# A change to a kernel

A Trainium2 kernel in Tile for eight cores. Each change is traced through the code before it is run; then its result is given, and at the end why.

## The inputs

From the reference program:

~~~python
kernel_name = 'mk_sandwich_d2_jaxref_r8_bdbc2e'
~~~

The reference program's inputs, by name, type and shape, before any split over the cores:

~~~text
L0_attn_hidden_states: bfloat16 [16, 256, 128]
L0_attn_Wq: bfloat16 [128, 128]
L0_attn_bq: bfloat16 [128]
L0_attn_Wk: bfloat16 [128, 128]
L0_attn_bk: bfloat16 [128]
L0_attn_Wv: bfloat16 [128, 128]
L0_attn_bv: bfloat16 [128]
L0_attn_Wo: bfloat16 [128, 128]
L0_attn_bo: bfloat16 [128]
L0_attn_ln_w: bfloat16 [128]
L0_attn_ln_b: bfloat16 [128]
L0_ffn_shared_w1: bfloat16 [512, 128]
L0_ffn_shared_w2: bfloat16 [128, 512]
L0_ffn_experts_w1: bfloat16 [8, 512, 128]
L0_ffn_experts_w2: bfloat16 [8, 128, 512]
L0_ffn_gate_w: bfloat16 [8, 128]
L1_attn_w_v: bfloat16 [128, 128]
L1_attn_b_v: bfloat16 [128]
L1_attn_w_wqk: bfloat16 [128, 256]
L1_attn_b_wqk: bfloat16 [256]
L1_attn_w_qk: bfloat16 [128, 256]
L1_attn_b_qk: bfloat16 [256]
L1_attn_w_out: bfloat16 [128, 128]
L1_attn_b_out: bfloat16 [128]
L1_attn_w_pos_embedding: bfloat16 [127]
L1_attn_pos_embedding: bfloat16 [511]
L1_ffn_Wr: bfloat16 [128, 16]
L1_ffn_Wg: bfloat16 [16, 128, 64]
L1_ffn_Wu: bfloat16 [16, 128, 64]
L1_ffn_Wd: bfloat16 [16, 64, 128]
L1_ffn_Sg: bfloat16 [128, 128]
L1_ffn_Su: bfloat16 [128, 128]
L1_ffn_Sd: bfloat16 [128, 128]
~~~

## The kernel

This version passes the check below. Lines that stand in the diff are not repeated here, as marked.

~~~python
# ... lines 1 to 7 stand in the diff
OP = mybir.AluOpType
AX = mybir.AxisListType
PSUM = bass.MemoryType.PSUM
EPS = 1e-5
NB = 2
S = 256
D = 128
NH = 16
# ... lines 16 to 123 stand in the diff
        self.rz = t([128, NB, 4, 32], F32, "rz")
        self.x1 = [t([128, 2, D], F32, f"xres{b}") for b in range(NB)]
# ... lines 126 to 135 stand in the diff
    def prep_w(self, e):
# ... lines 137 to 145 stand in the diff
        nc, wp = self.nc, self.wp
        st = wp.tile([128, n, 6], F32, name="bnst", tag=tag + "st")
        mv = wp.tile([128, n, 2], F32, name="bnmv", tag=tag + "mv")
        for i in range(n):
            nc.vector.bn_stats(st[:, i], y[:, i])
        for i in range(n):
            nc.vector.bn_aggr(mv[:, i], st[:, i])
        return mv
    def rstd(self, mv, tag):
        nc, wp = self.nc, self.wp
# ... lines 156 to 162 stand in the diff
        mv = self.stats(y, 2, "a")
        rs = self.rstd(mv, "a")
        t = wp.tile([128, 2, D], F32, name="lnt", tag="lnt")
        for i in range(2):
            nc.vector.tensor_scalar(t[:, i], y[:, i], mv[:, i, 0:1], rs[:, i:i + 1], OP.subtract, OP.mult)
        nc.vector.tensor_tensor(self.x1[b][:], t[:], x_in, OP.add)
    def ln(self, b):
        nc, wp = self.nc, self.wp
        mv = self.stats(self.x1[b], 2, "b")
        return mv, self.rstd(mv, "b")
# ... lines 173 to 197 stand in the diff
        nc.vector.reciprocal(rz, av[:, :, :, HD])
        nc.vector.tensor_tensor(out, av[:, :, :, 0:HD], rz.unsqueeze(3).broadcast_to([128, 2, NH, HD]), OP.mult)
    def transpose2(self, src, dst, tag):
# ... lines 201 to 207 stand in the diff
        T = 4
        x = self.x_bf[:].rearrange("p b i d -> p (b i) d")
        st = wp.tile([128, T, 6], F32, name="st0", bufs=1)
# ... lines 211 to 219 stand in the diff
        for b in range(NB):
            bs = slice(2 * b, 2 * b + 2)
            for i in (2 * b, 2 * b + 1):
                nc.vector.bn_stats(st[:, i], x[:, i])
                nc.vector.bn_aggr(mv[:, i], st[:, i])
            nc.scalar.activation(sd[:, 0, bs], mv[:, bs, 1], ACT.Sqrt, bias=bia[:, 0:1])
            nc.scalar.activation(sd[:, 1, bs], mv[:, bs, 1], ACT.Sqrt, bias=bia[:, 1:2], scale=1.0 + EPS)
            nc.vector.reciprocal(rs[:, :, bs], sd[:, :, bs])
            for i in (2 * b, 2 * b + 1):
# ... lines 229 to 235 stand in the diff
            qk = wp.tile([128, 2, 2 * D], BF, name="qk0")
            pss = []
# ... lines 238 to 244 stand in the diff
                nc.vector.reduce_sum(ss[:, i], sq[:].rearrange("p (h d) -> p h d", d=HD), axis=AX.X)
            nrm = wp.tile([128, 2, 32], F32, name="nrm0")
            nc.scalar.activation(nrm[:], ss[:], ACT.Sqrt)
            rn = wp.tile([128, 2, 32], F32, name="rn0")
            nc.vector.tensor_scalar(nrm[:], nrm[:], 1e-12, None, OP.max)
            nc.vector.reciprocal(rn[:], nrm[:])
            for i in range(2):
                nc.vector.tensor_tensor(qk[:, i].rearrange("p (h d) -> p h d", d=HD), pss[i][:, 0:2 * D].rearrange("p (h d) -> p h d", d=HD),
                                        rn[:, i].unsqueeze(2).broadcast_to([128, 32, HD]), OP.mult)
                nc.vector.tensor_copy(self.v1[0][b][:, i, :, 0:HD], pss[i][:, 2 * D:].rearrange("p (h d) -> p h d", d=HD))
# ... lines 255 to 269 stand in the diff
        av = self.attend(b, self.qT0[b], self.kz0[b], self.v1[0][b], 0)
        st = wp.tile([128, 2, NH, HD], BF, name="state", tag="state")
        self.normalise(av, self.rz[:, b, 0].rearrange("p (q h) -> p q h", q=2), st[:])
        sT = wp.tile([128, S], BF, name="stateT", tag="stateT")
        self.transpose2(st[:].rearrange("p q h d -> p q (h d)"), sT[:], "s")
        self.qT0[b] = sT
    def l0_step2(self, b):
        nc, wp = self.nc, self.wp
        av = self.attend(b, self.qT0[b], self.kz0[b], self.v1[0][b], 1)
        st = wp.tile([128, 2, NH, HD], BF, name="state2", tag="state")
        self.normalise(av, self.rz[:, b, 1].rearrange("p (q h) -> p q h", q=2), st[:])
        sT = wp.tile([128, S], BF, name="stateT2", tag="stateT")
        self.transpose2(st[:].rearrange("p q h d -> p q (h d)"), sT[:], "s")
        ops = self.pp.tile([128, 2, D], F32, name="ops", tag="ps")
        for i in range(2):
            nc.tensor.matmul(ops[:, i], sT[:, i * 128:(i + 1) * 128], self.wo[:], start=True, stop=True)
# ... lines 286 to 327 stand in the diff
        g2 = wp.tile([128, 2, 2], F32, name="g2", tag="g2")
        G = wp.tile([128, 2, 8], F32, name="G", tag="G")
        tmp = wp.tile([128, 2, 8], F32, name="Gt", tag="Gt")
        for i in range(2):
            nc.vector.max(m8[:, i], lg[:, i])
        nc.vector.tensor_tensor(dd[:], m8[:, :, 0], m8[:, :, 1], OP.subtract)
        th = wp.tile([128, 2], F32, name="th", tag="th")
        nc.scalar.activation(th[:], dd[:], ACT.Tanh, scale=0.5)
        nc.vector.tensor_scalar(g2[:, :, 0], th[:], 0.5, 0.5, OP.mult, OP.add)
        nc.vector.tensor_scalar(g2[:, :, 1], th[:], -0.5, 0.5, OP.mult, OP.add)
        for i in range(2):
# ... lines 339 to 351 stand in the diff
                    nc.tensor.matmul(yp[:, i], hs[:, c, i * 128:(i + 1) * 128], self.w2t[e][:, c], start=(c == 0), stop=(c == 3))
            if e == 8:
                nc.vector.tensor_copy(acc[:], yp[:])
# ... lines 355 to 386 stand in the diff
                for j in range(4):
                    for gg in range(2):
                        for hf in range(2):
                            r = slice(32 * (2 * gp + gg), 32 * (2 * gp + gg) + 32)
# ... lines 391 to 429 stand in the diff
        th = wp.tile([128, 2, 16], F32, name="th16", tag="th16")
        zs = wp.tile([128, 2], F32, name="zs", tag="zs")
        C = self.Cpad[b]
        for i in range(2):
            nc.vector.max(m8[:, i], lg[:, i])
        nc.vector.tensor_scalar(nm[:], m8[:, :, 0], -0.5, None, OP.mult)
        for i in range(2):
            nc.scalar.activation(th[:, i], lg[:, i], ACT.Tanh, bias=nm[:, i:i + 1], scale=0.5)
        nc.vector.tensor_scalar(th[:], th[:], -0.5, 0.5, OP.mult, OP.add)
        nc.vector.reciprocal(th[:], th[:])
        nc.vector.tensor_scalar(th[:], th[:], -1.0, None, OP.add)
        nc.vector.reduce_sum(zs[:], th[:], axis=AX.X)
        nc.vector.reciprocal(zs[:], zs[:])
        for i in range(2):
            nc.vector.tensor_scalar(lg[:, i], lg[:, i], m8[:, i, 1:2], zs[:, i:i + 1], OP.is_ge, OP.mult)
        nc.vector.tensor_tensor(C[:, :, 0:16], th[:], lg[:], OP.mult)
        CT = wp.tile([128, S], BF, name="CT", tag="CT")
        self.transpose2(C, CT[:], "c")
        Cb = wp.tile([128, 8, S], BF, name="Cb", tag="Cb")
        for q in range(4):
            ps = self.pp.tile([128, 2, S], F32, name="cbps", tag="ps")
# ... lines 451 to 464 stand in the diff
                nc.vector.tensor_tensor(h[:, c0:c1], gu[:, 1, 0:n], sg[:, 0:n], OP.mult)
            else:
                uc = wp.tile([128, 2, S], BF, name="uc", tag="uc", bufs=3)
                nc.vector.tensor_tensor(uc[:], gu[:, 1], Cb[:, c0:c1], OP.mult)
                nc.vector.tensor_tensor(h[:, c0:c1], uc[:], sg[:], OP.mult)
        for i in range(2):
            for c in range(9):
                nc.tensor.matmul(yp[:, i], h[:, c, i * 128:(i + 1) * 128], self.wd[:, c], start=(c == 0), stop=(c == 8))
        mv = self.stats(yp, 2, "a")
        rs = self.rstd(mv, "a")
        t = wp.tile([128, 2, D], F32, name="lnt2", tag="lnt")
        for i in range(2):
            nc.vector.tensor_scalar(t[:, i], yp[:, i], mv[:, i, 0:1], rs[:, i:i + 1], OP.subtract, OP.mult)
        nc.vector.tensor_tensor(mine, t[:], self.x1[b][:], OP.add)
def kernel(tc, ins, outs):
    nc = tc.nc
    out = outs[0]
    net = Net(tc, ins, outs)
# ... lines 483 to 508 stand in the diff
~~~

## The check

Each version is built for the chip and then run in the instruction-level simulator with its race detector on. The run must end, and the outputs must be finite and agree with the reference within bounds. A version can fail by a data race, a semaphore race, a deadlock, NaN or inf, wrong values, a read of memory that it has not written, or a refusal by the build. The simulator fills memory that was never written with NaN and refuses most reads of bytes that still belong to an earlier tile. Tile gives a tile its slot at its first write; tiles of one tag take their slots in the order in which the code first writes them, while other ready work may be reordered; a deadlock over slots is found when the kernel is built.

## Change 1, to the kernel above

~~~diff
--- before.py
+++ after.py
@@ -1,7 +1,7 @@
+import numpy as np
 import concourse.bass as bass
 import concourse.tile as tile
 from concourse import mybir
-from concourse.masks import make_identity
 F32 = mybir.dt.float32
 BF = mybir.dt.bfloat16
 ACT = mybir.ActivationFunctionType
@@ -16,108 +16,116 @@
 HD = 8
 def input_shard_spec():
     return {"L0_attn_hidden_states": (("core_a", "core_b", "hbm"), None, None)}
+def const_table():
+    p = np.arange(128)
+    bf = np.zeros((128, 384), np.float32)
+    bf[p, p] = 1.0
+    bf[0, 128:256] = 1.0
+    bf[p, 256 + 127 - p] = 1.0
+    words = (bf.view(np.uint32) >> 16).astype(np.uint16).view(np.float32)
+    rest = np.zeros((128, 8), np.float32)
+    rest[p, (p // HD) % 4] = 1.0
+    rest[:, 4:6] = -0.5
+    rest[:, 6] = EPS
+    rest[:, 7] = EPS * EPS
+    return np.concatenate([words, rest], axis=1)
 class Net:
     def __init__(self, tc, ins, outs):
         self.tc, self.nc, self.outs = tc, tc.nc, outs
+        self.xT, self.G, self.Cb, self.qk1 = [None] * NB, [None] * NB, [None] * NB, [None] * NB
         self.ins = {k: v[tuple(slice(None) for _ in v.shape)] for k, v in ins.items()}
     def load(self, cp):
         nc, ins = self.nc, self.ins
         t = lambda shape, dt, name: cp.tile(shape, dt, name=name)
+        sync, act, gp = nc.sync, nc.scalar, nc.gpsimd
         self.x_bf = t([128, NB, 2, D], BF, "x_bf")
         xin = ins["L0_attn_hidden_states"]
-        for b in range(NB):
-            nc.sync.dma_start(out=self.x_bf[:, b], in_=xin[b].rearrange("(i p) d -> p i d", p=128))
+        sync.dma_start(out=self.x_bf[:, 0], in_=xin[0].rearrange("(p i) d -> p i d", i=2))
         self.wqkv = t([128, 3, D], BF, "wqkv")
-        for i, n in enumerate(("Wq", "Wk", "Wv")):
-            nc.scalar.dma_start(out=self.wqkv[:, i], in_=ins["L0_attn_" + n][:, :])
+        self.cst = t([128, 200], F32, "cst")
+        act.dma_start(out=self.cst[:], in_=nc.inline_tensor(const_table(), name="const_table")[:, :])
+        self.lnwb = t([128, 2], BF, "lnwb")
         self.bqkv = t([128, 3 * D], BF, "bqkv")
         nc.vector.memset(self.bqkv[:], 0.0)
+        gp.dma_start(out=self.lnwb[:, 0:1], in_=ins["L0_attn_ln_w"].unsqueeze(1))
+        gp.dma_start(out=self.lnwb[:, 1:2], in_=ins["L0_attn_ln_b"].unsqueeze(1))
+        for i, n in enumerate(("Wq", "Wk", "Wv")):
+            (act, sync, act)[i].dma_start(out=self.wqkv[:, i], in_=ins["L0_attn_" + n][:, :])
+        sync.dma_start(out=self.x_bf[:, 1], in_=xin[1].rearrange("(p i) d -> p i d", i=2))
         for i, n in enumerate(("bq", "bk", "bv")):
-            nc.gpsimd.dma_start(out=self.bqkv[0:1, i * D:(i + 1) * D], in_=ins["L0_attn_" + n].unsqueeze(0))
-        self.lnwb = t([128, 2], BF, "lnwb")
-        for i, n in enumerate(("ln_w", "ln_b")):
-            nc.sync.dma_start(out=self.lnwb[:, i:i + 1], in_=ins["L0_attn_" + n].unsqueeze(1))
-        self.identf = t([128, 128], F32, "identf")
-        make_identity(nc, self.identf[:])
-        self.ident = t([128, 128], BF, "ident")
-        nc.vector.tensor_copy(self.ident[:], self.identf[:])
-        self.row0 = t([128, 128], BF, "row0")
-        nc.vector.memset(self.row0[:], 0.0)
-        nc.vector.memset(self.row0[0:1, :], 1.0)
-        self.maskf = t([128, 4], F32, "maskf")
-        nc.vector.reduce_sum(self.maskf[:], self.identf[:].rearrange("p (g j d) -> p j g d", g=4, j=4), axis=AX.XY)
+            sync.dma_start(out=self.bqkv[0:1, i * D:(i + 1) * D], in_=ins["L0_attn_" + n].unsqueeze(0))
+        cb = self.cst[:].bitcast(BF)
+        self.ident, self.row0, self.flip = cb[:, 0:128], cb[:, 128:256], cb[:, 256:384]
+        self.maskf = self.cst[:, 192:196]
+        self.nhalf = self.cst[:, 196:198]
+        self.epsc = self.cst[:, 198:200]
         self.selm = t([128, 4, S], BF, "selm")
-        nc.vector.tensor_copy(self.selm[:], self.maskf[:].unsqueeze(2).broadcast_to([128, 4, S]))
-        self.selc = t([128, 8, 128], BF, "selc")
-        nc.vector.tensor_copy(self.selc[:].rearrange("p c (a f) -> p (c a) f", a=2), self.identf[:, 0:16].unsqueeze(2).broadcast_to([128, 16, 64]))
-        self.Cpad = [t([128, 2, 128], BF, f"Cpad{b}") for b in range(NB)]
-        for b in range(NB):
-            nc.gpsimd.memset(self.Cpad[b][:], 0.0)
-        self.nhalf = t([128, 2], F32, "nhalf")
-        nc.vector.memset(self.nhalf[:], -0.5)
+        gp.tensor_copy(self.selm[:], self.maskf.unsqueeze(2).broadcast_to([128, 4, S]))
         self.v1 = []
         for layer in range(2):
             row = []
             for b in range(NB):
                 v = t([128, 2, NH, HD + 1], BF, f"v1_{layer}_{b}")
-                nc.gpsimd.memset(v[:], 1.0)
+                gp.memset(v[:], 1.0)
                 row.append(v)
             self.v1.append(row)
+        self.vlh = [t([128, 2, NH, 2, HD + 1], BF, f"vlh{b}") for b in range(NB)]
+        self.Cpad = [t([128, 2, 128], BF, f"Cpad{b}") for b in range(NB)]
         self.lnwbf = t([128, 2], F32, "lnwbf")
         nc.vector.tensor_copy(self.lnwbf[:], self.lnwb[:])
+        self.bo = t([128, D], BF, "bo")
+        sync.dma_start(out=self.bo[:], in_=ins["L0_attn_bo"].partition_broadcast(128))
         self.wo = t([128, D], BF, "wo")
-        nc.sync.dma_start(out=self.wo[:], in_=ins["L0_attn_Wo"][:, :])
-        self.bo = t([128, D], BF, "bo")
-        nc.gpsimd.dma_start(out=self.bo[:], in_=ins["L0_attn_bo"].partition_broadcast(128))
-        self.gw = t([128, D], BF, "gw")
-        nc.vector.memset(self.gw[:], 0.0)
-        nc.sync.dma_start(out=self.gw[0:8, :], in_=ins["L0_ffn_gate_w"][:, :])
+        sync.dma_start(out=self.wo[:], in_=ins["L0_attn_Wo"][:, :])
         self.w1n = t([128, 9, 4, D], BF, "w1n")
         self.w2n = t([128, 9, 512], BF, "w2n")
-        nc.sync.dma_start(out=self.w1n[:, 8], in_=ins["L0_ffn_shared_w1"].rearrange("(p c) d -> p c d", c=4))
-        nc.sync.dma_start(out=self.w2n[:, 8], in_=ins["L0_ffn_shared_w2"][:, :])
+        sync.dma_start(out=self.w1n[:, 8], in_=ins["L0_ffn_shared_w1"].rearrange("(p c) d -> p c d", c=4))
+        sync.dma_start(out=self.w2n[:, 8], in_=ins["L0_ffn_shared_w2"][:, :])
         for h in range(2):
             es = slice(4 * h, 4 * h + 4)
-            nc.sync.dma_start(out=self.w1n[:, es], in_=ins["L0_ffn_experts_w1"][es].rearrange("e (p c) d -> p e c d", c=4))
-            nc.sync.dma_start(out=self.w2n[:, es], in_=ins["L0_ffn_experts_w2"][es].rearrange("e d h -> d e h"))
+            sync.dma_start(out=self.w1n[:, es], in_=ins["L0_ffn_experts_w1"][es].rearrange("e (p c) d -> p e c d", c=4))
+            sync.dma_start(out=self.w2n[:, es], in_=ins["L0_ffn_experts_w2"][es].rearrange("e d h -> d e h"))
+        self.gw = t([128, D], BF, "gw")
+        gp.memset(self.gw[:], 0.0)
+        sync.dma_start(out=self.gw[0:8, :], in_=ins["L0_ffn_gate_w"][:, :])
+        for b in range(NB):
+            gp.memset(self.vlh[b][:], 0.0)
+            gp.memset(self.Cpad[b][:], 0.0)
+        self.selc = t([128, 8, 128], BF, "selc")
+        gp.tensor_copy(self.selc[:].rearrange("p c (a f) -> p (c a) f", a=2), self.ident[:, 0:16].unsqueeze(2).broadcast_to([128, 16, 64]))
         self.wv1 = t([128, D], BF, "wv1")
-        nc.sync.dma_start(out=self.wv1[:], in_=ins["L1_attn_w_v"][:, :])
+        sync.dma_start(out=self.wv1[:], in_=ins["L1_attn_w_v"][:, :])
         self.wwqk = t([128, 2 * D], BF, "wwqk")
-        nc.sync.dma_start(out=self.wwqk[:], in_=ins["L1_attn_w_wqk"][:, :])
+        sync.dma_start(out=self.wwqk[:], in_=ins["L1_attn_w_wqk"][:, :])
         self.wgqk = t([128, 2 * D], BF, "wgqk")
-        nc.sync.dma_start(out=self.wgqk[:], in_=ins["L1_attn_w_qk"][:, :])
+        sync.dma_start(out=self.wgqk[:], in_=ins["L1_attn_w_qk"][:, :])
         self.wout = t([128, D], BF, "wout")
-        nc.sync.dma_start(out=self.wout[:], in_=ins["L1_attn_w_out"][:, :])
+        sync.dma_start(out=self.wout[:], in_=ins["L1_attn_w_out"][:, :])
         self.b1v = t([128, D], BF, "b1v")
-        nc.gpsimd.dma_start(out=self.b1v[:], in_=ins["L1_attn_b_v"].partition_broadcast(128))
+        sync.dma_start(out=self.b1v[:], in_=ins["L1_attn_b_v"].partition_broadcast(128))
         self.b1o = t([128, D], BF, "b1o")
-        nc.gpsimd.dma_start(out=self.b1o[:], in_=ins["L1_attn_b_out"].partition_broadcast(128))
+        sync.dma_start(out=self.b1o[:], in_=ins["L1_attn_b_out"].partition_broadcast(128))
         bq4 = t([128, 8], BF, "bq4")
-        nc.gpsimd.dma_start(out=bq4[:, 0:2], in_=ins["L1_attn_b_wqk"].rearrange("(i p) -> p i", p=128))
-        nc.gpsimd.dma_start(out=bq4[:, 2:4], in_=ins["L1_attn_b_qk"].rearrange("(i p) -> p i", p=128))
-        nc.gpsimd.dma_start(out=bq4[:, 4:6], in_=ins["L1_attn_pos_embedding"][0:256].rearrange("(i p) -> p i", p=128))
+        sync.dma_start(out=bq4[:, 0:2], in_=ins["L1_attn_b_wqk"].rearrange("(i p) -> p i", p=128))
+        sync.dma_start(out=bq4[:, 2:4], in_=ins["L1_attn_b_qk"].rearrange("(i p) -> p i", p=128))
+        sync.dma_start(out=bq4[:, 4:6], in_=ins["L1_attn_pos_embedding"][0:256].rearrange("(i p) -> p i", p=128))
         for h in range(2):
-            nc.gpsimd.dma_start(out=bq4[h * 64:(h + 1) * 64, 6:7], in_=ins["L1_attn_w_pos_embedding"][0:64].unsqueeze(1))
+            sync.dma_start(out=bq4[h * 64:(h + 1) * 64, 6:7], in_=ins["L1_attn_w_pos_embedding"][0:64].unsqueeze(1))
         self.bq4r = bq4
         self.bq4 = t([128, 4], F32, "bq4f")
-        nc.vector.tensor_copy(self.bq4[:], bq4[:, 0:4])
-        self.flip = t([128, 128], BF, "flip")
-        nc.gpsimd.memset(self.flip[:], 0.0)
-        nc.gpsimd.affine_select(out=self.flip[:], in_=self.flip[:], compare_op=OP.not_equal, fill=1.0,
-                                base=-127, pattern=[[1, 128]], channel_multiplier=1)
         self.posb = t([128, 3], F32, "posb")
         self.wr = t([128, 16], BF, "wr")
-        nc.sync.dma_start(out=self.wr[:], in_=ins["L1_ffn_Wr"][:, :])
+        sync.dma_start(out=self.wr[:], in_=ins["L1_ffn_Wr"][:, :])
         self.wg = t([128, 18, 64], BF, "wg")
         self.wu = t([128, 18, 64], BF, "wu")
         self.wd = t([128, 9, D], BF, "wd")
         for w, n, s in ((self.wg, "Wg", "Sg"), (self.wu, "Wu", "Su")):
-            nc.sync.dma_start(out=w[:, 16:18].rearrange("p a f -> p (a f)"), in_=ins["L1_ffn_" + s][:, :])
-            nc.sync.dma_start(out=w[:, 0:16], in_=ins["L1_ffn_" + n].rearrange("e d f -> d e f"))
-        nc.sync.dma_start(out=self.wd[:, 8], in_=ins["L1_ffn_Sd"][:, :])
+            sync.dma_start(out=w[:, 16:18].rearrange("p a f -> p (a f)"), in_=ins["L1_ffn_" + s][:, :])
+            sync.dma_start(out=w[:, 0:16], in_=ins["L1_ffn_" + n].rearrange("e d f -> d e f"))
+        sync.dma_start(out=self.wd[:, 8], in_=ins["L1_ffn_Sd"][:, :])
         for h in range(2):
-            nc.sync.dma_start(out=self.wd[h * 64:(h + 1) * 64, 0:8],
-                              in_=ins["L1_ffn_Wd"].rearrange("(c two) f d -> two f c d", two=2)[h])
+            sync.dma_start(out=self.wd[h * 64:(h + 1) * 64, 0:8],
+                           in_=ins["L1_ffn_Wd"].rearrange("(c two) f d -> two f c d", two=2)[h])
         self.w1t = [t([128, 4, 128], BF, f"w1t{e}") for e in range(9)]
         self.w2t = [t([128, 4, 128], BF, f"w2t{e}") for e in range(9)]
         self.gwt = t([128, 8], BF, "gwt")
@@ -126,10 +134,11 @@
     def prep_small(self):
         nc = self.nc
         ps = self.pp.tile([128, 128], BF, name="prep_ps", tag="ps")
-        nc.tensor.transpose(ps[:], self.gw[:], self.ident[:])
+        nc.tensor.transpose(ps[:], self.gw[:], self.ident)
         nc.vector.tensor_copy(self.gwt[:], ps[:, 0:8])
         pf = self.pp.tile([128, 4], F32, name="flip_ps", tag="ps")
-        nc.tensor.matmul(pf[:, 0:3], self.flip[:], self.bq4r[:, 4:7], start=True, stop=True)
+        nc.tensor.matmul(pf[:, 0:3], self.flip, self.bq4r[:, 4:7], start=True, stop=True)
+        nc.vector.tensor_copy(self.bq4[:], self.bq4r[:, 0:4])
         nc.vector.tensor_copy(self.posb[:, 0:1], pf[:, 1:2])
         nc.vector.tensor_copy(self.posb[:, 1:2], pf[:, 0:1])
         nc.vector.tensor_copy(self.posb[:, 2:3], pf[:, 2:3])
@@ -137,9 +146,9 @@
         nc = self.nc
         ps = self.pp.tile([128, 2, 4, 128], BF, name="prepw_ps", tag="ps")
         for c in range(4):
-            nc.tensor.transpose(ps[:, 0, c], self.w1n[:, e, c], self.ident[:])
+            nc.tensor.transpose(ps[:, 0, c], self.w1n[:, e, c], self.ident)
         for c in range(4):
-            nc.tensor.transpose(ps[:, 1, c], self.w2n[:, e].rearrange("p (q c) -> p c q", c=4)[:, c], self.ident[:])
+            nc.tensor.transpose(ps[:, 1, c], self.w2n[:, e].rearrange("p (q c) -> p c q", c=4)[:, c], self.ident)
         nc.vector.tensor_copy(self.w1t[e][:], ps[:, 0])
         nc.vector.tensor_copy(self.w2t[e][:], ps[:, 1])
     def stats(self, y, n, tag):
@@ -156,7 +165,7 @@
         ve = wp.tile([128, 2], F32, name="ve", tag=tag + "ve")
         nc.vector.tensor_scalar(ve[:], mv[:, :, 1], EPS, None, OP.add)
         rs = wp.tile([128, 2], F32, name="rs", tag=tag + "rs")
-        nc.gpsimd.tensor_tensor(rs[:], ve[:], self.nhalf[:], OP.pow)
+        nc.gpsimd.tensor_tensor(rs[:], ve[:], self.nhalf, OP.pow)
         return rs
     def add_ln(self, b, y, x_in):
         nc, wp = self.nc, self.wp
@@ -173,25 +182,32 @@
     def attend(self, b, qT, kz, v1, slot, bias=None):
         nc = self.nc
         av = self.pp.tile([128, 2, NH, HD + 1], F32, name="av", tag="ps")
-        first = True
-        for kt in range(2):
-            for gp in range(2):
-                for jp in range(2):
-                    sim = self.bp.tile([128, 2, 2, S], F32, name="sim", tag="big")
-                    for jj in range(2):
-                        for gg in range(2):
-                            g, j = 2 * gp + gg, 2 * jp + jj
-                            r = slice(32 * g, 32 * g + 32)
-                            nc.tensor.matmul(sim[:, gg, jj], kz[r, j, kt * 128:(kt + 1) * 128], qT[r, :], start=True, stop=True)
-                    ex = self.wp.tile([128, 2, 2, S], BF, name="ex", tag="ex", bufs=4)
-                    nc.scalar.activation(ex[:], sim[:], ACT.Exp, bias=0.0 if bias is None else bias[:, kt:kt + 1])
-                    for gg in range(2):
-                        for jj in range(2):
-                            h = 4 * (2 * gp + gg) + 2 * jp + jj
-                            for qt in range(2):
-                                nc.tensor.matmul(av[:, qt, h], ex[:, gg, jj, qt * 128:(qt + 1) * 128], v1[:, kt, h],
-                                                 start=first, stop=True, skip_group_check=True)
-                                first = False
+        todo = []
+        state = {"first": True}
+        def weigh(kt, gp, jp, ex):
+            for gg in range(2):
+                for jj in range(2):
+                    h = 4 * (2 * gp + gg) + 2 * jp + jj
+                    for qt in range(2):
+                        nc.tensor.matmul(av[:, qt, h], ex[:, gg, jj, qt * 128:(qt + 1) * 128], v1[:, kt, h],
+                                         start=state["first"], stop=True, skip_group_check=True)
+                        state["first"] = False
+        for c in range(8):
+            kt, gp, jp = c // 4, c % 2, (c // 2) % 2
+            sim = self.bp.tile([128, 2, 2, S], F32, name="sim", tag="big")
+            for jj in range(2):
+                for gg in range(2):
+                    g, j = 2 * gp + gg, 2 * jp + jj
+                    r = slice(32 * g, 32 * g + 32)
+                    nc.tensor.matmul(sim[:, gg, jj], kz[r, j, kt * 128:(kt + 1) * 128], qT[r, :], start=True, stop=True)
+            ex = self.wp.tile([128, 2, 2, S], BF, name="ex", tag="ex", bufs=6)
+            nc.scalar.activation(ex[:], sim[:], ACT.Exp, bias=0.0 if bias is None else bias[:, kt:kt + 1])
+            todo.append((kt, gp, jp, ex))
+            if c % 2 and len(todo) > 2:
+                weigh(*todo.pop(0))
+                weigh(*todo.pop(0))
+        for w in todo:
+            weigh(*w)
         return av
     def normalise(self, av, rz, out):
         nc = self.nc
@@ -201,7 +217,7 @@
         nc = self.nc
         ps = self.pp.tile([128, 2, 128], BF, name="tp", tag="ps")
         for i in range(2):
-            nc.tensor.transpose(ps[:, i], src[:, i], self.ident[:])
+            nc.tensor.transpose(ps[:, i], src[:, i], self.ident)
         nc.vector.tensor_copy(dst, ps[:].rearrange("p i q -> p (i q)"))
     def start(self):
         nc, wp = self.nc, self.wp
@@ -211,9 +227,7 @@
         mv = wp.tile([128, T, 2], F32, name="mv0", bufs=1)
         sd = wp.tile([128, 2, T], F32, name="sd0", bufs=1)
         rs = wp.tile([128, 2, T], F32, name="rs0", bufs=1)
-        bia = wp.tile([128, 2], F32, name="bia0", bufs=1)
-        nc.vector.memset(bia[:, 0:1], EPS)
-        nc.vector.memset(bia[:, 1:2], EPS * EPS)
+        bia = self.epsc
         self.L = wp.tile([128, T, D], F32, name="L", bufs=1)
         xi = wp.tile([128, T, D], BF, name="xi", bufs=1)
         self.qT0, self.kz0 = [None] * NB, [None] * NB
@@ -229,7 +243,7 @@
                 nc.vector.tensor_scalar(xi[:, i], x[:, i], mv[:, i, 0:1], rs[:, 1, i:i + 1], OP.subtract, OP.mult)
             xps = self.pp.tile([128, 2, 128], BF, name="xps", tag="ps")
             for i in range(2):
-                nc.tensor.transpose(xps[:, i], xi[:, 2 * b + i], self.ident[:])
+                nc.tensor.transpose(xps[:, i], xi[:, 2 * b + i], self.ident)
             xT = wp.tile([128, S], BF, name="xT0")
             nc.vector.tensor_scalar(xT[:], xps[:].rearrange("p i q -> p (i q)"), self.lnwbf[:, 0:1], self.lnwbf[:, 1:2], OP.mult, OP.add)
             ss = wp.tile([128, 2, 32], F32, name="ss0")
@@ -238,7 +252,7 @@
             for i in range(2):
                 ps = self.pp.tile([128, 3 * D], F32, name="qkvps", tag="ps")
                 pss.append(ps)
-                nc.tensor.matmul(ps[:], self.row0[:], self.bqkv[:], start=True, stop=False)
+                nc.tensor.matmul(ps[:], self.row0, self.bqkv[:], start=True, stop=False)
                 nc.tensor.matmul(ps[:], xT[:, i * 128:(i + 1) * 128], self.wqkv[:].rearrange("p a d -> p (a d)"), start=False, stop=True)
                 sq = wp.tile([128, 2 * D], F32, name="sq0")
                 nc.scalar.activation(sq[:], ps[:, 0:2 * D], ACT.Square)
@@ -255,15 +269,17 @@
             tps = self.pp.tile([128, 2, 2, 128], BF, name="qkT", tag="ps")
             for a in range(2):
                 for i in range(2):
-                    nc.tensor.transpose(tps[:, a, i], qk[:, i, a * D:(a + 1) * D], self.ident[:])
+                    nc.tensor.transpose(tps[:, a, i], qk[:, i, a * D:(a + 1) * D], self.ident)
             qT = wp.tile([128, S], BF, name=f"qT0_{b}", bufs=1)
             kz = wp.tile([128, 4, S], BF, name=f"kz0_{b}", bufs=1)
-            nc.vector.tensor_copy(qT[:], tps[:, 0].rearrange("p i q -> p (i q)"))
+            nc.scalar.copy(qT[:], tps[:, 0].rearrange("p i q -> p (i q)"))
             kT = tps[:, 1].rearrange("p i q -> p (i q)")
             nc.vector.tensor_tensor(kz[:], kT.unsqueeze(1).broadcast_to([128, 4, S]), self.selm[:], OP.mult)
             self.qT0[b], self.kz0[b] = qT, kz
+        nm = wp.tile([128, T], F32, name="nm0", bufs=1)
+        nc.gpsimd.tensor_scalar(nm[:], mv[:, :, 0], -1.0, None, OP.mult)
         for i in range(T):
-            nc.vector.tensor_scalar(self.L[:, i], x[:, i], mv[:, i, 0:1], rs[:, 0, i:i + 1], OP.subtract, OP.mult)
+            nc.gpsimd.tensor_scalar(self.L[:, i], x[:, i], nm[:, i:i + 1], rs[:, 0, i:i + 1], OP.add, OP.mult)
             nc.gpsimd.tensor_tensor(self.L[:, i], self.L[:, i], self.bo[:], OP.add)
     def l0_step1(self, b):
         wp = self.wp
@@ -286,42 +302,43 @@
         y = wp.tile([128, 2, D], F32, name="y0", tag="y")
         nc.vector.tensor_tensor(y[:], ops[:], self.L[:, 2 * b:2 * b + 2], OP.add)
         self.add_ln(b, y, self.x_bf[:, b])
+        self.l0_gate(b)
     def normed_T(self, b, split):
         nc, wp = self.nc, self.wp
         mv, rs = self.ln(b)
         hi = wp.tile([128, 2, D], BF, name="xhi", tag="xhi")
-        n = 2 if split else 1
-        xT = wp.tile([128, n, S], BF, name="xTn", tag=f"xTn{n}")
-        ps = self.pp.tile([128, n, 2, 128], BF, name="xnps", tag="ps")
-        if split:
-            xn = wp.tile([128, 2, D], F32, name="xn", tag="xn")
-            lo = wp.tile([128, 2, D], BF, name="xlo", tag="xlo")
-            for i in range(2):
-                nc.vector.tensor_scalar(xn[:, i], self.x1[b][:, i], mv[:, i, 0:1], rs[:, i:i + 1], OP.subtract, OP.mult)
-            nc.vector.tensor_copy(hi[:], xn[:])
-            nc.vector.tensor_tensor(lo[:], xn[:], hi[:], OP.subtract)
-        else:
-            for i in range(2):
-                nc.vector.tensor_scalar(hi[:, i], self.x1[b][:, i], mv[:, i, 0:1], rs[:, i:i + 1], OP.subtract, OP.mult)
-        for i in range(2):
-            nc.tensor.transpose(ps[:, 0, i], hi[:, i], self.ident[:])
-        if split:
-            for i in range(2):
-                nc.tensor.transpose(ps[:, 1, i], lo[:, i], self.ident[:])
-        nc.vector.tensor_copy(xT[:], ps[:].rearrange("p n i q -> p n (i q)"))
-        return xT
+        xT = wp.tile([128, S], BF, name="xTn", tag="xTn")
+        ps = self.pp.tile([128, 2, 128], BF, name="xnps", tag="ps")
+        for i in range(2):
+            nc.vector.tensor_scalar(hi[:, i], self.x1[b][:, i], mv[:, i, 0:1], rs[:, i:i + 1], OP.subtract, OP.mult)
+            nc.tensor.transpose(ps[:, i], hi[:, i], self.ident)
+        if not split:
+            nc.vector.tensor_copy(xT[:].rearrange("p (q i) -> p i q", i=2), ps[:])
+            return xT
+        nc.vector.tensor_copy(xT[:], ps[:].rearrange("p i q -> p (i q)"))
+        nm = wp.tile([128, 2], F32, name="nmx", tag="nmx")
+        xn = wp.tile([128, 2, D], F32, name="xn", tag="xn")
+        lo = wp.tile([128, 2, D], BF, name="xlo", tag="xlo")
+        loT = wp.tile([128, S], BF, name="xloT", tag="xloT")
+        nc.gpsimd.tensor_scalar(nm[:], mv[:, :, 0], -1.0, None, OP.mult)
+        for i in range(2):
+            nc.gpsimd.tensor_scalar(xn[:, i], self.x1[b][:, i], nm[:, i:i + 1], rs[:, i:i + 1], OP.add, OP.mult)
+        nc.vector.tensor_tensor(lo[:], xn[:], hi[:], OP.subtract)
+        self.transpose2(lo, loT[:], "lo")
+        return xT, loT
     def gate_logits(self, xT, w, n, tag):
         nc = self.nc
         ps = self.pp.tile([128, 2, n], F32, name="glps", tag="ps")
         for i in range(2):
             for a in range(2):
-                nc.tensor.matmul(ps[:, i], xT[:, a, i * 128:(i + 1) * 128], w[:], start=(a == 0), stop=(a == 1))
+                nc.tensor.matmul(ps[:, i], xT[a][:, i * 128:(i + 1) * 128], w[:], start=(a == 0), stop=(a == 1))
         lg = self.wp.tile([128, 2, n], F32, name="lg", tag=tag)
         nc.vector.tensor_copy(lg[:], ps[:])
         return lg
-    def l0_ffn(self, b):
+    def l0_gate(self, b):
         nc, wp = self.nc, self.wp
         xT = self.normed_T(b, True)
+        self.xT[b] = xT[0]
         lg = self.gate_logits(xT, self.gwt, 8, "lg8")
         m8 = wp.tile([128, 2, 8], F32, name="m8", tag="m8")
         dd = wp.tile([128, 2], F32, name="dd", tag="dd")
@@ -339,13 +356,13 @@
             nc.vector.tensor_scalar(tmp[:, i], lg[:, i], m8[:, i, 0:1], g2[:, i, 0:1], OP.is_equal, OP.mult)
             nc.vector.tensor_scalar(G[:, i], lg[:, i], m8[:, i, 1:2], g2[:, i, 1:2], OP.is_equal, OP.mult)
         nc.vector.tensor_tensor(G[:], G[:], tmp[:], OP.add)
+        self.G[b] = G
+    def l0_ffn(self, b):
+        nc, wp = self.nc, self.wp
+        xT, G = self.xT[b], self.G[b]
         acc = wp.tile([128, 2, D], F32, name="facc", tag="facc")
-        for e in (8, 0, 1, 2, 3, 4, 5, 6, 7):
-            hp = self.bp.tile([128, 4, S], F32, name="hp", tag="big")
-            for c in range(4):
-                nc.tensor.matmul(hp[:, c], self.w1t[e][:, c], xT[:, 0], start=True, stop=True)
-            hs = wp.tile([128, 4, S], BF, name="hs", tag="hs", bufs=3)
-            nc.scalar.activation(hs[:], hp[:], ACT.Silu)
+        todo = []
+        def down(e, hs):
             yp = self.pp.tile([128, 2, D], F32, name="yp", tag="ps")
             for i in range(2):
                 for c in range(4):
@@ -355,32 +372,52 @@
             else:
                 for i in range(2):
                     nc.vector.scalar_tensor_tensor(acc[:, i], yp[:, i], G[:, i, e:e + 1], acc[:, i], OP.mult, OP.add)
+        for e in (8, 0, 1, 2, 3, 4, 5, 6, 7):
+            hp = self.bp.tile([128, 4, S], F32, name="hp", tag="big")
+            for c in range(4):
+                nc.tensor.matmul(hp[:, c], self.w1t[e][:, c], xT[:], start=True, stop=True)
+            hs = wp.tile([128, 4, S], BF, name="hs", tag="hs", bufs=4)
+            nc.scalar.activation(hs[:], hp[:], ACT.Silu)
+            todo.append((e, hs))
+            if len(todo) > 1:
+                down(*todo.pop(0))
+        down(*todo.pop(0))
         self.add_ln(b, acc, self.x1[b][:])
-    def l1_attn(self, b):
+        self.l1_pre(b)
+    def l1_pre(self, b):
         nc, wp = self.nc, self.wp
         xT = self.normed_T(b, False)
-        v1 = self.v1[1][b]
-        vp = self.pp.tile([128, 2, D], F32, name="v1ps", tag="ps")
-        for i in range(2):
-            nc.tensor.matmul(vp[:, i], xT[:, 0, i * 128:(i + 1) * 128], self.wv1[:], start=True, stop=True)
-        for i in range(2):
-            nc.vector.tensor_tensor(v1[:, i, :, 0:HD], vp[:, i].rearrange("p (h d) -> p h d", d=HD),
-                                    self.b1v[:].rearrange("p (h d) -> p h d", d=HD), OP.add)
-        qT, kz = [], []
-        for a, w in enumerate((self.wgqk, self.wwqk)):
+        v1, vlh = self.v1[1][b], self.vlh[b]
+        qT, kz = [None, None], [None, None]
+        for a, w in ((1, self.wwqk), (0, self.wgqk)):
             bi = 2 if a == 0 else 0
             pq = self.pp.tile([128, 2, S], F32, name="pq", tag="ps")
-            for c in range(2):
-                nc.tensor.matmul(pq[:, c], w[:, c * D:(c + 1) * D], xT[:, 0], start=True, stop=True)
+            for c in (1, 0):
+                nc.tensor.matmul(pq[:, c], w[:, c * D:(c + 1) * D], xT[:], start=True, stop=True)
+            kb = wp.tile([128, S], BF, name="kb", tag=f"kb{a}")
+            nc.vector.tensor_scalar(kb[:], pq[:, 1], self.bq4[:, bi + 1:bi + 2], None, OP.add)
             q = wp.tile([128, S], BF, name="q1", tag=f"q1{a}")
             nc.vector.tensor_scalar(q[:], pq[:, 0], self.bq4[:, bi:bi + 1], None, OP.add)
             k = wp.tile([128, 4, S], BF, name="k1", tag=f"k1{a}")
-            nc.vector.scalar_tensor_tensor(k[:], pq[:, 1].unsqueeze(1).broadcast_to([128, 4, S]), self.bq4[:, bi + 1:bi + 2],
-                                           self.selm[:], OP.add, OP.mult)
-            qT.append(q)
-            kz.append(k)
-        wav = [self.pp.tile([128, 2, NH, HD + 1], F32, name=f"wav{hf}", tag="ps") for hf in range(2)]
-        first = [True, True]
+            nc.vector.tensor_tensor(k[:], kb[:].unsqueeze(1).broadcast_to([128, 4, S]), self.selm[:], OP.mult)
+            qT[a], kz[a] = q, k
+            if a == 1:
+                vp = self.pp.tile([128, 2, D], F32, name="v1ps", tag="ps")
+                for i in range(2):
+                    nc.tensor.matmul(vp[:, i], xT[:, i * 128:(i + 1) * 128], self.wv1[:], start=True, stop=True)
+                for i in range(2):
+                    nc.vector.tensor_tensor(v1[:, i, :, 0:HD], vp[:, i].rearrange("p (h d) -> p h d", d=HD),
+                                            self.b1v[:].rearrange("p (h d) -> p h d", d=HD), OP.add)
+                for hf in range(2):
+                    hs = slice(hf * 64, (hf + 1) * 64)
+                    nc.gpsimd.tensor_copy(vlh[hs, :, :, hf], v1[hs])
+        self.qk1[b] = (qT, kz)
+    def l1_attn(self, b):
+        nc, wp = self.nc, self.wp
+        qT, kz = self.qk1[b]
+        v1, vlh = self.v1[1][b], self.vlh[b]
+        wav = self.pp.tile([128, NH, 2, HD + 1], F32, name="wav", tag="ps")
+        exs = []
         for gp in range(2):
             sim = self.bp.tile([128, 2, 2, 4, 64], F32, name="wsim", tag="big")
             for i in range(2):
@@ -391,39 +428,42 @@
                             w0 = i * 128 + hf * 64
                             nc.tensor.matmul(sim[hf * 64:(hf + 1) * 64, gg, i, j], kz[1][r, j, w0:w0 + 64], qT[1][r, w0:w0 + 64],
                                              start=True, stop=True)
-            ex = wp.tile([128, 2, 2, 4, 64], BF, name="wex", tag="ex", bufs=4)
+            ex = wp.tile([128, 2, 2, 4, 64], BF, name="wex", tag="ex", bufs=6)
             nc.scalar.activation(ex[:], sim[:], ACT.Exp, bias=self.posb[:, 2:3], scale=HD ** -0.5)
-            for hf in range(2):
-                hs = slice(hf * 64, (hf + 1) * 64)
+            exs.append(ex)
+        for gp in range(2):
+            for i in range(2):
                 for gg in range(2):
-                    for i in range(2):
-                        for j in range(4):
-                            h = 4 * (2 * gp + gg) + j
-                            nc.tensor.matmul(wav[hf][hs, i, h], ex[hs, gg, i, j], v1[hs, i, h],
-                                             start=first[hf], stop=True, skip_group_check=True)
-                            first[hf] = False
-        wo = wp.tile([128, 2, NH, HD], F32, name="wo1", tag="wo1")
-        rzw = self.rz[:, b, 3].rearrange("p (q h) -> p q h", q=2)
-        for hf in range(2):
-            hs = slice(hf * 64, (hf + 1) * 64)
-            nc.vector.reciprocal(rzw[hs], wav[hf][hs, :, :, HD])
-            nc.vector.tensor_tensor(wo[hs], wav[hf][hs, :, :, 0:HD], rzw[hs].unsqueeze(3).broadcast_to([64, 2, NH, HD]), OP.mult)
+                    for j in range(4):
+                        h = 4 * (2 * gp + gg) + j
+                        nc.tensor.matmul(wav[64 * i:64 * i + 64, h], exs[gp][:, gg, i, j], vlh[:, i, h].rearrange("p a d -> p (a d)"),
+                                         start=(gp + gg + j == 0), stop=True, skip_group_check=True)
+        rzw = self.rz[:, b, 3].rearrange("p (f h) -> p h f", f=2)
+        wst = wp.tile([128, 2, NH, HD], BF, name="wst", tag="wst")
+        nc.vector.reciprocal(rzw, wav[:, :, :, HD])
+        nc.vector.tensor_tensor(wst[:].rearrange("p f h d -> p h f d"), wav[:, :, :, 0:HD], rzw.unsqueeze(3).broadcast_to([128, NH, 2, HD]), OP.mult)
+        wps = self.pp.tile([128, 2, 128], BF, name="wtp", tag="ps")
+        for f in range(2):
+            nc.tensor.transpose(wps[:, f], wst[:, f].rearrange("p h d -> p (h d)"), self.ident)
+        wT = wp.tile([128, S], BF, name="wT", tag="wT")
+        nc.vector.tensor_copy(wT[:].rearrange("p (i f q) -> p f i q", i=2, f=2), wps[:].rearrange("p f (i q) -> p f i q", i=2))
         av = self.attend(b, qT[0], kz[0], v1, 2, bias=self.posb)
-        go = wp.tile([128, 2, NH, HD], F32, name="go1", tag="go1")
-        self.normalise(av, self.rz[:, b, 2].rearrange("p (q h) -> p q h", q=2), go[:])
         st = wp.tile([128, 2, NH, HD], BF, name="state3", tag="state")
-        nc.vector.tensor_tensor(st[:], go[:], wo[:], OP.add)
+        self.normalise(av, self.rz[:, b, 2].rearrange("p (q h) -> p q h", q=2), st[:])
         sT = wp.tile([128, S], BF, name="stateT3", tag="stateT")
         self.transpose2(st[:].rearrange("p q h d -> p q (h d)"), sT[:], "s")
         ops = self.pp.tile([128, 2, D], F32, name="ops1", tag="ps")
         for i in range(2):
-            nc.tensor.matmul(ops[:, i], sT[:, i * 128:(i + 1) * 128], self.wout[:], start=True, stop=True)
+            for a, z in enumerate((wT, sT)):
+                nc.tensor.matmul(ops[:, i], z[:].rearrange("p (q i) -> p i q", i=2)[:, i], self.wout[:], start=(a == 0), stop=(a == 1))
         y = wp.tile([128, 2, D], F32, name="y1", tag="y")
         nc.vector.tensor_tensor(y[:], ops[:], self.b1o[:].unsqueeze(1).broadcast_to([128, 2, D]), OP.add)
         self.add_ln(b, y, self.x1[b][:])
-    def l1_ffn(self, b, mine):
+        self.l1_gate(b)
+    def l1_gate(self, b):
         nc, wp = self.nc, self.wp
         xT = self.normed_T(b, True)
+        self.xT[b] = xT[0]
         lg = self.gate_logits(xT, self.wr, 16, "lg16")
         m8 = wp.tile([128, 2, 8], F32, name="m8b", tag="m8")
         nm = wp.tile([128, 2], F32, name="nm", tag="nm")
@@ -451,14 +491,18 @@
             for cc in range(2):
                 nc.tensor.matmul(ps[:, cc], self.selc[:, 2 * q + cc], CT[:], start=True, stop=True)
             nc.vector.tensor_copy(Cb[:, 2 * q:2 * q + 2], ps[:])
+        self.Cb[b] = Cb
+    def l1_ffn(self, b, mine):
+        nc, wp = self.nc, self.wp
+        xT, Cb = self.xT[b], self.Cb[b]
         yp = self.pp.tile([128, 2, D], F32, name="yp1", tag="ps")
         h = wp.tile([128, 9, S], BF, name="h1", tag="h1")
         for (c0, c1) in ((8, 9), (0, 2), (2, 4), (4, 6), (6, 8)):
             n = c1 - c0
             gu = self.bp.tile([128, 2, 2, S], F32, name="gu", tag="big")
             for c in range(c0, c1):
-                nc.tensor.matmul(gu[:, 0, c - c0], self.wg[:, 2 * c:2 * c + 2].rearrange("p a f -> p (a f)"), xT[:, 0], start=True, stop=True)
-                nc.tensor.matmul(gu[:, 1, c - c0], self.wu[:, 2 * c:2 * c + 2].rearrange("p a f -> p (a f)"), xT[:, 0], start=True, stop=True)
+                nc.tensor.matmul(gu[:, 0, c - c0], self.wg[:, 2 * c:2 * c + 2].rearrange("p a f -> p (a f)"), xT[:], start=True, stop=True)
+                nc.tensor.matmul(gu[:, 1, c - c0], self.wu[:, 2 * c:2 * c + 2].rearrange("p a f -> p (a f)"), xT[:], start=True, stop=True)
             sg = wp.tile([128, 2, S], BF, name="sg", tag="sg", bufs=3)
             nc.scalar.activation(sg[:, 0:n], gu[:, 0, 0:n], ACT.Silu)
             if c0 == 8:
@@ -483,26 +527,25 @@
     with tc.sbuf_pool(name="const", bufs=1) as cp:
         net.load(cp)
         mine = cp.tile([128, NB, 2, D], BF, name="mine")
-        every = cp.tile([128, 8, NB * 2 * D], BF, name="every")
-        with tc.sbuf_pool(name="work", bufs=2) as wp, tc.psum_pool(name="big", bufs=2) as bp, tc.psum_pool(name="ps", bufs=4) as pp:
+        every = [cp.tile([128, 8, 2 * D], BF, name=f"every{b}") for b in range(NB)]
+        with tc.sbuf_pool(name="work", bufs=2) as wp, tc.psum_pool(name="big", bufs=3) as bp, tc.psum_pool(name="ps", bufs=2) as pp:
             net.wp, net.bp, net.pp = wp, bp, pp
             net.start()
             for b in range(NB):
                 net.l0_step1(b)
+            for b in range(NB):
+                net.l0_step2(b)
             net.prep_small()
             for e in (8, 0, 1, 2, 3, 4, 5, 6, 7):
                 net.prep_w(e)
-            for b in range(NB):
-                net.l0_step2(b)
             for b in range(NB):
                 net.l0_ffn(b)
             for b in range(NB):
                 net.l1_attn(b)
             for b in range(NB):
                 net.l1_ffn(b, mine[:, b])
-        with tc.collective(replica_groups=[list(range(8))], shared_outs=[every[:]], sems=1) as cc:
-            (recv,) = cc.sems
-            cc.remote_dma_broadcast_einops(every[:], mine[:].rearrange("p b i d -> p (b i d)"), remote_sem=recv, repeat="R p f -> S p R f")
-            cc.wait_inc(recv, 16, acquire=[every[:]])
-        nc.sync.dma_start(out=out[:, :, :].rearrange("(r b) (i p) d -> p r b i d", r=8, p=128),
-                          in_=every[:].rearrange("p r (b i d) -> p r b i d", b=NB, i=2))
+                with tc.collective(replica_groups=[list(range(8))], shared_outs=[every[b][:]], sems=1) as cc:
+                    (recv,) = cc.sems
+                    cc.remote_dma_broadcast_einops(every[b][:], mine[:, b].rearrange("p i d -> p (i d)"), remote_sem=recv, repeat="R p f -> S p R f")
+                    cc.wait_inc(recv, 16, acquire=[every[b][:]])
+                nc.sync.dma_start(out=out[:, :, :].rearrange("(r b) (p i) d -> b p r (i d)", b=NB, i=2)[b], in_=every[b][:])
~~~

### Trace

1. The diff, hunk by hunk.
 - `const_table()`: a [128, 200] F32 inline table replaces the built identity, row0, flip, mask and constants.
 - `load`: token layout becomes `(p i)`; DMAs move queues; `vlh`, `cst` are new; the `bq4` cast leaves `load`.
 - `prep_small`, `prep_w`: operands become views; the `bq4` cast arrives.
 - `rstd`: `self.nhalf` is a view.
 - `attend`: chunk order, `todo` queue, tag `ex` at 6 buffers.
 - `start`: `bia` is a view; one copy goes to ScalarE, L to GpSimd.
 - `l0_step2` ends in `self.l0_gate(b)`; `normed_T` and `gate_logits` use separate hi and lo tiles.
 - `l0_ffn` is split; `down` runs one expert late; it ends in `l1_pre`.
 - `l1_attn`: one `wav` bank, `wst`, `wT`; it ends in `l1_gate`.
 - `kernel`: `big` 3, `ps` 2; `l0_step2` moves above `prep_small`; one collective per b.

2. Table contents. `bf` is 128x384, cut to uint16 and viewed as float32: 192 words, plus 8, gives 200 columns. The bitcast view has 400 bf16 columns; ident, row0 and flip take 0:384. Mask is at words 192:196, -0.5 at 196:198, EPS and EPS² at 198:200. The row p mask bit `(p // HD) % 4` equals the old sum over g and d. The flip one sits at column 127-p, as the old affine_select put it. All of it lands through one DMA before the readers.

3. PSUM space. A `big` tile is 2·2·256·4 = 4096 B, two banks, so 3 slots take 6. The largest `ps` tile is `prepw_ps`, 2·4·128·2 = 2048 B, so 2 slots take 2. The total is 8 banks of 8.

4. Can two `ps` slots deadlock? In `start`, xps takes slot 0, the two `qkvps` take 1 and 0, and `qkT` waits for the qk and v copies, which need nothing further from `ps`. In `l1_attn`, `wav` is first written before `wps`, then `av`; `wav` is finished by the `wst` product, which does not wait on `wps`. In `l1_ffn`, `yp` gets its slot only at its first matmul. No cycle appears.

5. `attend` queue. c=0,1 leave 2 entries; c=3 makes 4 and pops 2; c=5 and c=7 likewise; the last 2 drain after the loop. At most 4 `ex` are live against 6. The kt=0 chunks (c=0..3) precede kt=1, so each `av[:, qt, h]` is overwritten after the one start and then added to. The two row tiles of a chunk write `sim[:, gg]`, each gg being its own 2 KiB bank.

6. `wav` accumulation. The start is at gp+gg+j = 0 for i=0 (partitions 0-63) and i=1 (64-127). The Trainium skill's PSUM page says a start clears the bank only on the quadrants written, so the two starts do not disturb each other. Each h column block of 18 is written once per i. `vlh` is zero off the half's block, so half hf's keys reach only `[.., hf, :]`.

7. Token order. Position (p, i) now holds token 2p+i. Layer 0 attention uses no positional bias, so the permutation is harmless. The non-split `normed_T` writes `"p (q i) -> p i q"`, which restores natural order for windows and bias; the `ops1` lhsT picks tokens 2q+i, and the output access `(p i)` undoes it. `wT` as (i f q) is natural order too.

8. Shared tag `xTn`, 2 slots. The writes run gate 0, gate 1, l1_pre 0, l1_pre 1, l1_gate 0, l1_gate 1. The third write follows, in code, all reads in `l0_ffn(0)`; slot 1 stays with gate 1 until `l0_ffn(1)` has been written out. `G` and `Cb` have two writes each per layer.

9. Moved reads: who writes `gwt` before `gate_logits` reads it? Every printed mention is followed. `load` has only `self.gwt = t([128, 8], BF, "gwt")`, with no memset and no DMA. The one writer is in `prep_small`: `nc.vector.tensor_copy(self.gwt[:], ps[:, 0:8])`.

10. The new order in `kernel` is start; `l0_step1(0)`, `l0_step1(1)`; `l0_step2(0)`, `l0_step2(1)`; then `net.prep_small()`. `l0_step2` now ends `self.add_ln(b, y, self.x_bf[:, b])` and `self.l0_gate(b)`. `l0_gate` runs `lg = self.gate_logits(xT, self.gwt, 8, "lg8")`, whose matmuls take `w[:]` as the moving operand. For b=0 that is i=0,1 with a=0,1: four reads of `gwt`, and four more for b=1, all before the writer appears in the code.

11. Could the tracked dependences put the copy first? Tile records dependences in program order, so a read that precedes the write makes the later copy wait on the reads (write after read), not the reverse. Before the change the only reader was `l0_ffn`, after `prep_small`, so the order held. The tile has no slot at the read either, since a slot comes with the first write. Nothing else fills those bytes.

12. Other `prep_small` products: `bq4` is first read in `l1_pre` and `posb` in `l1_attn`, both after it. `w1t`, `w2t` are read in `l0_ffn`, after `prep_w`. `gwt` is the only one crossed by the move.

13. Remaining places. GpSimd operands in `start` and `normed_T` are all SBUF. `vlh` copies read `v1` after both VectorE adds, and its zeros come from `load`. Each collective has its own `every[b]`, and the store follows `wait_inc` with `acquire`.

14. Weighing. The one certain fault is the gate matmul on `gwt`, met for b=0 in `l0_step2` on every schedule. Being never written, the bytes would be NaN if the read were let through, but the read itself comes first. The forecast is a failure by reading memory that was never written.

Verdict before the run: it reads memory that it has not written, or goes out of bounds (chance of passing: 3 in 100).

### Result

The version read memory that it had not written, or went out of bounds.

~~~text
concourse.bass_interp.WorkerFailure: Worker process crashed during simulation: 1 (exit code 1), 2 (exit code 1), 3 (exit code 1), 4 (exit code 1), 5 (exit code 1), 6 (exit code 1), 7 (exit code 1), 8 (exit code 1)
Worker 1 raised RuntimeError: Attempt to read data for sbuf tensor gwt_201 (id: 58) accessed memory that's uninitialized
(The other workers' errors are in this exception's `raised`, and on stderr.)
~~~

## Trying a fix

Steps 9 to 11 already name this fault: the message's sbuf tensor `gwt_201` (id 58) is `self.gwt`, read uninitialized by the gate matmuls in `l0_step2`. A repair can supply its copy earlier; moving only `prep_small` leaves the expert preparation and gates where the change put them.

~~~diff
--- before.py
+++ after.py
@@ -534,7 +534,7 @@
             for b in range(NB):
                 net.l0_step1(b)
+            net.prep_small()
             for b in range(NB):
                 net.l0_step2(b)
-            net.prep_small()
             for e in (8, 0, 1, 2, 3, 4, 5, 6, 7):
                 net.prep_w(e)
~~~

The copy into `gwt` now precedes all eight gate matmuls, which depend on it. `prep_small` needs only loaded weights and the constant table. Its two `ps` tiles are emptied by copies that need no later tile, so two slots suffice and PSUM stays at 8 banks. The remaining risk is a fault hidden so far: the `vlh` copies on GpSimd, the window token order, or the two collectives inside the loop. None shows an error on the printed code. Chance of passing: 82 in 100.

The patched version passed the check.

The run confirms that `gwt` was the fault and that the moved call brought no failure in the simulator; the patched version was not run on a chip. The patch cures it: the copy now feeds the gate matmuls. It gives up the later place of all of `prep_small`, the `flip`, `posb` and `bq4` work included. Splitting off the `gw` transpose and its copy would have moved less.

## Why change 1 failed

The deciding rule, that a read of unwritten memory is refused, comes from the check; that a later writer waits for the read, and cannot feed it, comes from the order of the code, from which Tile takes its dependences. Before the change the gate stood in `l0_ffn`, below `prep_small`. The result on a chip could not be trusted either (not run): the gate logits would be computed from whatever bytes SBUF held.

The trace in hindsight. Steps 9 and 10 decided it, and their count of four reads per b holds (two i, two a).

Step 8 is false where it says "`G` and `Cb` have two writes each per layer". `G` is made only in `l0_gate` and `Cb` only in `l1_gate`, so each tag gets two tiles in the whole kernel, one per b.

The result bears out step 11 in that the reads were not held back for the copy. Its remark that the tile has no slot at the read is not what stopped the version: the build went through, and the read reached memory during simulation. The pass of the patched version shows, in the simulator only, that the slots, accumulation and token order of steps 4 to 8 brought no failure.

To carry over. When a call is moved earlier or a callee gains a new tail, list each tile the tail reads and find the line that writes it; under Tile a writer placed later in the code comes after the read and cannot feed it.
